# Conditioned GRU, hash-routed expert layer and two further recurrent layers

A Trainium2 kernel in raw Bass, and a series of changes to it. Each change is traced through the code, then its result is given.

The kernel keeps the whole sequence of 64 steps in `xs` and updates it in place through three phases: a gated recurrence with a token shift, 16 experts of 512 slots each, and two further recurrent layers. The tensor engine multiplies into eight PSUM banks that each phase assigns anew; the scalar engine applies activations and rounds most of the high halves of split operands, and the vector engine makes most of the low halves and the elementwise state updates. The sync engine streams inputs, weights, expert rows and results, while the pool engine adds, scatters rows to their expert slots and gathers them back. Steps are handled in pairs, unrolled at both ends and looped with `Fori` between. Semaphores whose counts follow the step, pair or expert number order most hand-overs between engines.

## The inputs

The reference program's inputs, by name, type and shape:

~~~text
x: float32 [128, 64, 256]
cond_1024: float32 [128, 256]
itok_BxS_2_50255: int32 [128, 64]
L0_cond_W_z: float32 [256, 256]
L0_cond_U_z: float32 [256, 256]
L0_cond_C_z: float32 [256, 256]
L0_cond_b_z: float32 [256]
L0_cond_W_r: float32 [256, 256]
L0_cond_U_r: float32 [256, 256]
L0_cond_C_r: float32 [256, 256]
L0_cond_b_r: float32 [256]
L0_cond_W: float32 [256, 256]
L0_cond_U: float32 [256, 256]
L0_cond_C: float32 [256, 256]
L0_cond_b: float32 [256]
L1_cond_time_maa_k: float32 [256]
L1_cond_time_maa_r: float32 [256]
L1_cond_w_recept: float32 [256, 256]
L1_cond_w_key: float32 [16, 256, 512]
L1_cond_w_value: float32 [16, 512, 256]
L2_cond_W: float32 [256, 512]
L2_cond_b: float32 [256]
L2_cond_alpha: float32 [256]
L3_cond_Wx: float32 [256, 256]
L3_cond_Wh: float32 [256, 256]
L3_cond_b: float32 [256]
~~~

## The kernel

This version passes the check below. Parts that the changes do not touch are left out, as marked.

~~~python
import numpy as np
from contextlib import ExitStack
import concourse.bass as bass
import concourse.mybir as mybir
F32 = mybir.dt.float32
F32R = mybir.dt.float32r
I32 = mybir.dt.int32
ALU = mybir.AluOpType
ACT = mybir.ActivationFunctionType
AX = mybir.AxisListType
P = 128
B, T, D = 128, 64, 256
K = D // P
W = K * B
NP = T // 2
E, F = 16, 512
C = B * T // E
FT = F // P
ST = C // P
NSLOT = E * C
HASH = 5099 % E
NVEC = 8
V_BZ, V_BR, V_BH, V_MK, V_MR, V_B2, V_AL, V_B3 = range(NVEC)
C_R, C_Z, C_H = range(3)
U_R, U_Z, U_H, L2_H, L3_H = range(5)
S_R, S_Z, S_H, S_REC, S_L2, S_L3 = range(6)
HI, LO = 0, 1
AHEAD = 4
EARLY = 2
def wait_past(eng, sem, count):
    if not isinstance(count, int) or count > 0:
        eng.wait_ge(sem, count)
def exists(m, end=NP, start=0):
    return not isinstance(m, int) or start <= m < end
def build(nc, x, cond, ids, cmats, mats, smats, vecs, w_key, w_value, out, rows, yrows):
    with ExitStack() as ctx:
        scope = [ctx]
        def sb(name, shape, dt=F32):
            return scope[0].enter_context(nc.sbuf_tensor(name, shape, dt))
        def sem(name):
            return ctx.enter_context(nc.semaphore(name))
        bank = [ctx.enter_context(nc.psum_tensor(f"bank{i}", [P, 512], F32)) for i in range(8)]
        def pair_of(bk):
            return bk[:, :].rearrange("p (o s b) -> p o s b", o=K, s=2)
        xs = sb("xs", [P, (T + 1) * W])
        wm = sb("wm", [P, 5, K, D])
        wr = sb("wr", [P, 6, 2, K, D], F32R)
        vec = sb("vec", [P, NVEC, K])
        leak_t = sb("leak_t", [P, W])
        ident = sb("ident", [P, P])
        slot_i = sb("slot_i", [P, T], I32)
        idx = sb("idx", [P, 4], I32)
        wkv = sb("wkv", [P, 2, 2, K * F])
        ein = sb("ein", [P, 2, ST, D])
        rr = sb("rr", [P, 2, 2 * W])
        dx2 = sb("dx2", [P, 2 * W])
        xr = sb("xr", [P, 2 * W])
        xrs = sb("xrs", [P, 2, 2, K, B], F32R)
        with ExitStack() as phase:
            scope[0] = phase
            wc = sb("wc", [P, 3, K, D])
            zeros = sb("zeros", [P, D])
            warm = sb("warm", [P, 1])
            onehot = sb("onehot", [P, E, T])
            eidx = sb("eidx", [P, E, T])
            carry = sb("carry", [P, E * T])
            count = sb("count", [P, E * T])
            total, before = sb("total", [P, E]), sb("before", [P, E])
            lower = sb("lower", [P, P])
# ... lines 70 to 72 left out
        wkr = sb("wkr", [P, 2, 2, K, F], F32R)
        wvr = sb("wvr", [P, 2, 2, FT, D], F32R)
        with ExitStack() as phase:
            scope[0] = phase
# ... lines 77 to 79 left out
            h = sb("h", [P, 2, W])
            rg = sb("rg", [P, K, B])
            zg = sb("zg", [P, K, B])
            hh = sb("hh", [P, K, B])
            wh = sb("wh", [P, W])
            dx = sb("dx", [P, 2, W])
            xk = sb("xk", [P, W])
            row = sb("row", [P, 4, D])
        with ExitStack() as phase:
            scope[0] = phase
            einr = sb("einr", [P, 2, K, C], F32R)
            hrel = sb("hrel", [P, 2, C])
            hsq = sb("hsq", [P, C])
            hidr = sb("hidr", [P, 2, FT, C], F32R)
            yo = sb("yo", [P, 2, ST, D])
        with ExitStack() as phase:
            scope[0] = phase
            yrow = sb("yrow", [P, 4, D])
            x2s = sb("x2s", [P, 2, 2, K, B], F32R)
            x3s = sb("x3s", [P, 2, 2, K, B], F32R)
            h2 = sb("h2", [P, 2, W])
            h3 = sb("h3", [P, 4, W])
            g2 = sb("g2", [P, W])
            gz, pre, hl = sb("gz", [P, W]), sb("pre", [P, W]), sb("hl", [P, W])
        x0_in, x_in, c_in, id_in = sem("x0_in"), sem("x_in"), sem("c_in"), sem("id_in")
        cm_in = [sem(f"cm_in_{g}") for g in "rzh"]
        um_in, ws_in, wrest_in = sem("um_in"), sem("ws_in"), sem("wrest_in")
        zfill, zeros_set = sem("zfill"), sem("zeros_set")
        consts, const_step, warmed = sem("consts"), sem("const_step"), sem("warmed")
        leak_ready = sem("leak_ready")
        route_step = sem("route_step")
        total_ready, before_mm, slots_ready = sem("total_ready"), sem("before_mm"), sem("slots_ready")
        v_mm, v_ready = sem("v_mm"), sem("v_ready")
        ws_hi, ws_lo = sem("ws_hi"), sem("ws_lo")
        x_hi, x_lo = sem("x_hi"), sem("x_lo")
# ... lines 115 to 142 left out
        FIRST = 4
        row_slots = range(4)
        def loads_of(n):
            if isinstance(n, int) and n < FIRST:
                return 16
            return (n - (FIRST - 2)) * 16
        ZPARTS = 4
        ZR = NSLOT // ZPARTS
        def at(t):
            return bass.ds(t * W + W, W)
        def pair(n, before=0):
            return bass.ds(n * 2 * W + (1 - before) * W, 2 * W)
        def half(k):
            return slice(k * B, (k + 1) * B)
        def split_of(tile):
            return lambda c, k: tile[:, c, :, k, :]
        block = ctx.enter_context(nc.Block())
        @block.sync
        def _(sp):
            sp.dma_start(xs[:, 0:W], cond).then_inc(c_in, 16)
            sp.dma_start(vec[:, :, :], vecs).then_inc(c_in, 16)
            sp.dma_start(xs[:, pair(0)], x[:, 0:2 * W]).then_inc(x0_in, 16)
            sp.dma_start(wsrc[:, 0:3, :, :], smats[:, 0:3, :, :]).then_inc(ws_in, 16)
            sp.dma_start(wm[:, U_R:U_H + 1, :, :], mats[:, U_R:U_H + 1, :, :]).then_inc(um_in, 16)
            sp.dma_start(xs[:, W + 2 * W:W + FIRST * 2 * W], x[:, 2 * W:FIRST * 2 * W]).then_inc(x_in, 16)
            sp.wait_ge(zeros_set, 1)
            for i in range(ZPARTS):
                sp.dma_start(rows[i * ZR:(i + 1) * ZR, :].rearrange("(p s) d -> p s d", p=P),
                             zeros[:, :].unsqueeze(1).broadcast_to([P, ZR // P, D])).then_inc(zfill, 16)
            sp.dma_start(yrows[NSLOT:NSLOT + 1, :], zeros[0:1, :]).then_inc(zfill, 16)
            with sp.Fori(FIRST, NP) as n:
                sp.wait_ge(x_in, loads_of(n) - 16)
                sp.dma_start(xs[:, pair(n)], x[:, bass.ds(n * 2 * W, 2 * W)]).then_inc(x_in, 16)
            sp.dma_start(wsrc[:, 3:6, :, :], smats[:, 3:6, :, :]).then_inc(wrest_in, 16)
            sp.dma_start(wm[:, L2_H:L3_H + 1, :, :], mats[:, L2_H:L3_H + 1, :, :]).then_inc(wrest_in, 16)
            def load_kv(e, u):
                sp.dma_start(wkv[:, u, 0, :], w_key[:, bass.ds(e * K * F, K * F)]).then_inc(kv_in[u], 16)
                sp.dma_start(wkv[:, u, 1, :], w_value[:, bass.ds(e * FT * D, FT * D)]).then_inc(kv_in[u], 16)
            def load_rows(e, u):
                sp.dma_start(ein[:, u, :, :],
                             rows[bass.ds(e * C, C), :].rearrange("(s p) d -> p s d", p=P)).then_inc(ein_in[u], 16)
            def store(e, u):
                sp.wait_ge(o_ready, (e + 1) * 2)
                sp.dma_start(yrows[bass.ds(e * C, C), :].rearrange("(s p) d -> p s d", p=P),
                             yo[:, u, :, :]).then_inc(y_out[u], 16)
            load_kv(0, 0)
            load_kv(1, 1)
            for u in row_slots:
                sp.wait_ge(scat[u], 16 * (T // 4))
            load_rows(0, 0)
            load_rows(1, 1)
            with sp.Fori(1, E // 2) as n:
                for u in range(2):
                    sp.wait_ge(w_lo, (2 * n + u - 1) * 2)
                    load_kv(2 * n + u, u)
                    sp.wait_ge(einT_mm, (2 * n + u - 1) * K)
                    load_rows(2 * n + u, u)
                    store(2 * n + u - 2, u)
            for e in range(E - 2, E):
                store(e, e % 2)
            with sp.Fori(0, NP) as n:
                sp.wait_ge(out_ready, n + 1)
                sp.dma_start(out[:, bass.ds(n * 2 * W, 2 * W)], xs[:, pair(n)]).then_inc(stored, 16)
            sp.wait_ge(stored, 16 * NP)
        @block.tensor
        def _(pe):
            gates = [bank[0:2], bank[2:4], bank[4:6]]
            MISC, TR = bank[6], bank[7]
            def prod32(dst, w, rhs, start):
                for o in range(K):
                    for k in range(K):
                        mm = pe.matmul(dst(o), w[:, k, o * P:(o + 1) * P], rhs(k),
                                       start=start and o == 0 and k == 0, stop=k == K - 1, skip_group_check=True)
                return mm
            def receptance(n, bk):
                pe.wait_ge(xr_lo, n + 1)
                wait_past(pe, rec_sig, n)
                prod_split(bk, S_REC, split_of(xrs)).then_inc(rec_mm, 1)
            def prod_split(bk, m, rhs, first=0, last=6 * K):
                passes = [(o, k, a, b) for o in range(K) for k in range(K) for a, b in ((HI, HI), (HI, LO), (LO, HI))]
                for o, k, a, b in passes[first:last]:
                    mm = pe.matmul(pair_of(bk)[:, o, :, :], wr[:, m, a, k, o * P:(o + 1) * P], rhs(b, k),
                                   start=(o, k, a, b) == (0, 0, HI, HI), stop=False, skip_group_check=True)
                return mm
            def step_of(bk, s):
                return lambda o: pair_of(bk)[:, o, s, :]
            pe.wait_ge(c_in, 32)
            for g, m in enumerate((C_R, C_Z, C_H)):
                pe.wait_ge(cm_in[m], 16)
                prod32(lambda o: gates[g][1][:, half(o)], wc[:, m, :, :], lambda k: xs[:, half(k)], True).then_inc(v_mm, 1)
                if g == 0:
                    pe.wait_ge(consts, 4)
                    pe.wait_ge(total_ready, 1)
                    pe.matmul(MISC[:, 0:E], lower[:, :], total[:, :], start=True, stop=True).then_inc(before_mm, 1)
            def turn_rows(t):
                pe.wait_ge(xk_ready, t + 1)
                wait_past(pe, row_ready, t)
                for k in range(K):
                    mm = pe.transpose(TR[:, k * P:(k + 1) * P], xk[:, half(k)], ident[:, :])
                mm.then_inc(tr_mm, 1)
            def pair_a(n, q):
# ... lines 244 to 284 left out
            TT, HB, OB = bank[0:2], bank[2:4], bank[4:8]
            def turn_in(e, u, n):
                pe.wait_ge(ein_in[u], (n + 1) * 16)
                wait_past(pe, ein_lo, e * K)
                for k in range(K):
                    for s in range(ST):
                        mm = pe.transpose(TT[k][:, s * P:(s + 1) * P], ein[:, u, s, k * P:(k + 1) * P], ident[:, :])
                    mm.then_inc(einT_mm, 1)
            def hidden(e, u):
                pe.wait_ge(ein_lo, (e + 1) * K)
                pe.wait_ge(w_lo, e * 2 + 1)
                for f in range(FT):
                    wait_past(pe, rel_ready, e * FT + f - 1)
                    for k in range(K):
                        for a, b in ((HI, HI), (HI, LO), (LO, HI)):
                            mm = pe.matmul(HB[f % 2][:, :], wkr[:, u, a, k, f * P:(f + 1) * P], einr[:, b, k, :],
                                           start=k == 0 and (a, b) == (HI, HI), stop=k == K - 1 and a == LO)
                    mm.then_inc(h_mm, 1)
            def project(e, u):
                pe.wait_ge(w_lo, (e + 1) * 2)
                wait_past(pe, o_ready, (e - 1) * 2)
                for f in range(FT):
                    pe.wait_ge(hid_lo, e * FT + f + 1)
                    for s in range(ST):
                        for a, b in ((HI, HI), (HI, LO), (LO, HI)):
                            mm = pe.matmul(OB[2 * u + s // 2][:, (s % 2) * D:(s % 2 + 1) * D],
                                           hidr[:, a, f, s * P:(s + 1) * P], wvr[:, u, b, f, :],
                                           start=f == 0 and s % 2 == 0 and (a, b) == (HI, HI),
                                           stop=f == FT - 1 and a == LO, skip_group_check=True)
                mm.then_inc(o_mm, 1)
            def experts(i, last=False):
                for u in range(2):
                    hidden(2 * i + u, u)
                    if not (last and u):
                        turn_in(2 * i + u + 1, 1 - u, i + u)
                    project(2 * i + u, u)
            receptance(1, MISC)
            turn_in(0, 0, 0)
            pe.wait_ge(rec_sig, EARLY)
            experts(0)
            with pe.Fori(1, E // 2 - 1) as i:
                experts(i)
            experts(E // 2 - 1, last=True)
            G, Q, REC, Y = bank[0:2], bank[2:4], bank[4], bank[6:8]
            def turn_y(n, q, count):
                wait_past(pe, ry_ready, n - 1)
                for s in range(2):
                    pe.wait_ge(gath[2 * q + s], count * 16)
                    for k in range(K):
                        mm = pe.transpose(Y[q][:, s * W + k * B:s * W + (k + 1) * B],
                                          yrow[:, 2 * q + s, k * P:(k + 1) * P], ident[:, :])
                mm.then_inc(yT_mm, 1)
            def proj2(n, q):
                pe.wait_ge(x2_lo, n + 1)
                prod_split(G[q], S_L2, split_of(x2s)).then_inc(x2_used, 1)
            def proj3(n, q):
                pe.wait_ge(x3_lo, n + 1)
                prod_split(Q[q], S_L3, split_of(x3s)).then_inc(x3_used, 1)
            def step3(t, q, s):
                pe.wait_ge(h3_ready, t + 1)
                prod32(step_of(Q[q], s), wm[:, L3_H, :, :], lambda k: h3[:, (2 * q + s - 1) % 4, half(k)], False).then_inc(p3_mm, 1)
            def step2(t, q, s):
                pe.wait_ge(h2_ready, t + 1)
                prod32(step_of(G[q], s), wm[:, L2_H, :, :], lambda k: h2[:, 1 - s, half(k)], False).then_inc(g_mm, 1)
            def pair_c(n, q, i):
                if exists(n):
                    step2(2 * n, q, 0)
                if exists(n + 1):
                    proj2(n + 1, 1 - q)
                if exists(n + 3):
                    turn_y(n + 3, 1 - q, i + 2 + q)
                if exists(n - 2):
                    step3(2 * n - 3, q, 1)
                if exists(n):
                    step2(2 * n + 1, q, 1)
                if exists(n - 1):
                    proj3(n - 1, 1 - q)
                if exists(n + 3, start=EARLY + 1):
                    receptance(n + 3, REC)
                if exists(n - 1):
                    step3(2 * n - 2, 1 - q, 0)
            pe.wait_ge(o_ready, E * 2)
            receptance(EARLY, REC)
            for n in range(-AHEAD, 4):
                pair_c(n, n % 2, n // 2)
            with pe.Fori(2, NP // 2 - 2) as i:
                pair_c(2 * i, 0, i)
                pair_c(2 * i + 1, 1, i)
            for n in range(NP - AHEAD, NP + 2):
                pair_c(n, n % 2, n // 2)
        @block.scalar
        def _(act):
            def own_wait():
                act.wait_ge(zeros_set, 1)
            act.dma_start(id_i[:, :], ids).then_inc(id_in, 16)
            for m in (C_R, C_Z, C_H):
                act.dma_start(wc[:, m, :, :], cmats[:, m, :, :]).then_inc(cm_in[m], 16)
            act.wait_ge(zeros_set, 1)
            act.activation(warm[:, :], zeros[:, 0:1], ACT.Sigmoid).then_inc(warmed, 1)
            gates = [bank[0:2], bank[2:4], bank[4:6]]
            MISC, TR = bank[6], bank[7]
            def split_matrix(m):
                act.activation(wr[:, m, HI, :, :], wsrc[:, m, :, :], ACT.Copy).then_inc(ws_hi, 1)
            def split_x(n, q):
                own_wait()
                if isinstance(n, int) and n == 0:
                    act.wait_ge(x0_in, 16)
                else:
                    act.wait_ge(x_in, loads_of(n))
                wait_past(act, proj_mm[2], n - 1)
                act.activation(xsp[:, q, HI, :, :, :].rearrange("p s k b -> p (s k b)"),
                               xs[:, pair(n)], ACT.Copy).then_inc(x_hi, 1)
            def row_out(t, u, sent):
                act.wait_ge(tr_mm, t + 1)
                wait_past(act, scat[u], sent * 16)
                act.activation(row[:, u, :], TR[:, 0:D], ACT.Copy).then_inc(row_ready, 1)
            def split_first(j):
                if j == 0:
                    act.wait_ge(slots_ready, 1)
                    act.wait_ge(zfill, 16 * (ZPARTS + 1))
                    act.wait_ge(kv_in[0], 32)
                act.activation((wkr, wvr)[j][:, 0, HI, :, :].rearrange("p a b -> p (a b)"), wkv[:, 0, j, :], ACT.Copy)\
                   .then_inc(w_hi, 1)
            def high_xr(n):
                act.wait_ge(xr_ready, n + 1)
                wait_past(act, rec_mm, n)
                act.activation(xrs[:, HI, :, :, :].rearrange("p s k b -> p (s k b)"), xr[:, :], ACT.Copy)\
                   .then_inc(xr_hi, 1)
            def receptance(n, q, bk):
                act.wait_ge(rec_mm, n + 1)
                act.activation(rr[:, q, :].rearrange("p (s k b) -> p k s b", s=2, k=K), pair_of(bk), ACT.Sigmoid)\
                   .then_inc(rec_sig, 1)
            def spare(t):
                if t == T - 8:
                    act.wait_ge(wrest_in, 32)
                if T - 8 <= t < T - 5:
                    split_matrix(3 + t - (T - 8))
                if t == T - 5:
                    split_first(0)
                if t == T - 4:
                    high_xr(0)
                if t == T - 3:
                    split_first(1)
                if t == T - 1:
                    receptance(0, 0, MISC)
                    high_xr(1)
# ... lines 431 to 462 left out
            for n in range(NP - 4, NP):
                pair_a(n, n % 2, n // 2)
            row_out(T - 1, 3, T // 4 - 1)
            receptance(1, 1, MISC)
            high_xr(2)
            TT, HB, OB = bank[0:2], bank[2:4], bank[4:8]
            def split_in(e):
                for k in range(K):
                    act.wait_ge(einT_mm, e * K + k + 1)
                    if k == 0:
                        wait_past(act, h_mm, e * FT)
                    act.activation(einr[:, HI, k, :], TT[k][:, :], ACT.Copy).then_inc(ein_hi, 1)
            def expert(e, u, sent, last=False):
                for f in range(FT):
                    act.wait_ge(h_mm, e * FT + f + 1)
                    wait_past(act, sq_ready, e * FT + f - 1)
                    act.activation(hrel[:, f % 2, :], HB[f % 2][:, :], ACT.Relu).then_inc(rel_ready, 1)
                if not last:
                    split_in(e + 1)
                act.wait_ge(o_mm, e + 1)
                wait_past(act, y_out[u], sent * 16)
                for j in range(2):
                    act.activation(yo[:, u, 2 * j:2 * j + 2, :].rearrange("p s d -> p (s d)"),
                                   OB[2 * u + j][:, :], ACT.Copy).then_inc(o_ready, 1)
            split_in(0)
            expert(0, 0, 0)
            expert(1, 1, 0)
            with act.Fori(1, E // 2 - 1) as i:
                expert(2 * i, 0, i)
                expert(2 * i + 1, 1, i)
            expert(E - 2, 0, E // 2 - 1)
            expert(E - 1, 1, E // 2 - 1, last=True)
            G, Q, REC = bank[0:2], bank[2:4], bank[4]
            def flat(t, c):
                return t[:, c, :, :, :].rearrange("p s k b -> p (s k b)")
            def high_x2(n):
                own_wait()
                act.wait_ge(x2_ready, n + 1)
                wait_past(act, x2_used, n)
                act.activation(flat(x2s, HI), xs[:, pair(n)], ACT.Copy).then_inc(x2_hi, 1)
            def high_x3(n):
                own_wait()
                act.wait_ge(x3_ready, 2 * n + 2)
                wait_past(act, x3_used, n)
                act.activation(flat(x3s, HI), xs[:, pair(n)], ACT.Copy).then_inc(x3_hi, 1)
            def gate2(t, q, s):
                act.wait_ge(g_mm, t + 1)
                for k in range(K):
                    a = act.activation(g2[:, half(k)], pair_of(G[q])[:, k, s, :], ACT.Sigmoid,
                                       bias=vec[:, V_B2, k:k + 1])
                a.then_inc(g_sig, 1)
            def state2(t, s):
                act.wait_ge(pre_ready, t + 1)
                act.activation(h2[:, s, :], pre[:, :], ACT.Tanh).then_inc(h2_ready, 1)
            def state3(t, q, s, n):
                act.wait_ge(p3_mm, t + 1)
                wait_past(act, out_ready, n - 1)
                for k in range(K):
                    a = act.activation(h3[:, 2 * q + s, half(k)], pair_of(Q[q])[:, k, s, :], ACT.Tanh,
                                       bias=vec[:, V_B3, k:k + 1])
                a.then_inc(h3_ready, 1)
            def pair_c(n, q):
                if exists(n - 1):
                    high_x3(n - 1)
                if exists(n):
                    gate2(2 * n, q, 0)
                if exists(n - 2):
                    state3(2 * n - 4, q, 0, n - 2)
                if exists(n):
                    state2(2 * n, 0)
                if exists(n + 3, start=AHEAD - 1):
                    high_xr(n + 3)
                if exists(n - 2):
                    state3(2 * n - 3, q, 1, n - 2)
                if exists(n):
                    gate2(2 * n + 1, q, 1)
                if exists(n + 2):
                    high_x2(n + 2)
                if exists(n):
                    state2(2 * n + 1, 1)
                if exists(n + 3, start=EARLY):
                    receptance(n + 3, 1 - q, REC)
# ... lines 545 to 552 left out
        def _(dve):
            gates = [bank[0:2], bank[2:4], bank[4:6]]
            MISC = bank[6]
            dve.memset(zeros[:, :], 0.0).then_inc(zeros_set, 1)
            dve.memset(h[:, 0, :], 0.0).then_inc(h_ready, 1)
            chain = [0]
            def link(ins):
                chain[0] += 1
                ins.then_inc(route_step, 1)
                dve.wait_ge(route_step, chain[0])
# ... lines 563 to 577 left out
            def place(part):
                count3 = count[:, :].rearrange("p (e t) -> p e t", t=T)
                if part == 0:
                    dve.wait_ge(before_mm, 1)
                    link(dve.tensor_copy(before[:, :], MISC[:, 0:E]))
                    link(dve.tensor_tensor(count3, count3, before[:, :].unsqueeze(2).broadcast_to([P, E, T]),
                                           ALU.add))
                if part == 1:
                    link(dve.tensor_tensor(count3, count3, onehot[:, :, :], ALU.mult))
                if part == 2:
                    link(dve.tensor_reduce(pos[:, :], count3.rearrange("p e t -> p t e"), AX.X, ALU.add))
                if part == 3:
                    link(dve.tensor_single_scalar(keep[:, :], pos[:, :], float(C), ALU.is_le))
                    link(dve.tensor_scalar(slot_f[:, :], ef[:, :], float(C), float(-1 - NSLOT), ALU.mult, ALU.add))
                    link(dve.tensor_tensor(slot_f[:, :], slot_f[:, :], pos[:, :], ALU.add))
                    link(dve.tensor_tensor(slot_f[:, :], slot_f[:, :], keep[:, :], ALU.mult))
                    dve.tensor_scalar(slot_i[:, :], slot_f[:, :], float(NSLOT), None, ALU.add)\
                       .then_inc(slots_ready, 1)
            def low(dst, src, high, done):
                dve.tensor_tensor(dst, src, high.bitcast(F32), ALU.subtract).then_inc(done, 1)
            def low_matrix(m):
                dve.wait_ge(ws_hi, m + 1)
                low(wr[:, m, LO, :, :], wsrc[:, m, :, :], wr[:, m, HI, :, :], ws_lo)
            def low_x(n, q):
                dve.wait_ge(x_hi, n + 1)
                f = [xsp[:, q, c, :, :, :].rearrange("p s k b -> p (s k b)") for c in (HI, LO)]
                low(f[LO], xs[:, pair(n)], f[HI], x_lo)
# ... lines 605 to 609 left out
            def add_cond(g, n, q):
                if isinstance(n, int) and n == 0:
                    dve.wait_ge(v_ready, g + 1)
                dve.wait_ge(proj_mm[g], n + 1)
                bk = gates[g][q]
                dve.tensor_tensor(bk[:, :], bk[:, :], v2[:, g, :, :, :].rearrange("p k s b -> p (k s b)"),
                                  ALU.add).then_inc(cond_in[g], 1)
            for g in range(3):
                add_cond(g, 0, 0)
            low_x(1, 1)
            def mix(t, u):
                dve.wait_ge(dx_ready, t + 1)
                wait_past(dve, tr_mm, t)
                for k in range(K):
                    a = dve.scalar_tensor_tensor(xk[:, half(k)], dx[:, u, half(k)], vec[:, V_MK, k:k + 1],
                                                 xs[:, bass.ds(t * W + W + k * B, B)], ALU.mult, ALU.add)
                a.then_inc(xk_ready, 1)
            def low_first(j):
                part = [(wkr, wvr)[j][:, 0, c, :, :].rearrange("p a b -> p (a b)") for c in (HI, LO)]
                dve.wait_ge(w_hi, j + 1)
                low(part[LO], wkv[:, 0, j, :], part[HI], w_lo)
            def mix_r(n):
                dve.wait_ge(dx2_ready, n + 1)
                wait_past(dve, xr_lo, n)
                xr3, dx3 = (v[:, :].rearrange("p (s k b) -> p s k b", s=2, k=K) for v in (xr, dx2))
                x3 = xs[:, pair(n)].rearrange("p (s k b) -> p s k b", s=2, k=K)
                for k in range(K):
                    a = dve.scalar_tensor_tensor(xr3[:, :, k, :], dx3[:, :, k, :], vec[:, V_MR, k:k + 1],
                                                 x3[:, :, k, :], ALU.mult, ALU.add)
                a.then_inc(xr_ready, 1)
            def low_xr(n):
                dve.wait_ge(xr_hi, n + 1)
                f = [xrs[:, c, :, :, :].rearrange("p s k b -> p (s k b)") for c in (HI, LO)]
                low(f[LO], xr[:, :], f[HI], xr_lo)
            def spare(t):
                if t < 3:
                    place(t + 1)
                if t == 4:
                    dve.tensor_scalar(leak_t[:, :].rearrange("p (k b) -> p k b", k=K),
                                      vec[:, V_AL, :].unsqueeze(2).broadcast_to([P, K, B]), -1.0, 1.0,
                                      ALU.mult, ALU.add).then_inc(leak_ready, 1)
                if T - 8 <= t < T - 5:
                    low_matrix(3 + t - (T - 8))
                if t == T - 5:
                    mix_r(0)
                if t == T - 4:
                    low_first(0)
                if t == T - 3:
                    low_xr(0)
                if t == T - 2:
                    mix_r(1)
                    low_first(1)
            def pair_a(n, q):
                for s in range(2):
# ... lines 664 to 667 left out
                    dve.wait_ge(r_sig, t + 1)
                    dve.tensor_tensor(r, r, hp, ALU.mult).then_inc(rh_ready, 1)
                    dve.wait_ge(z_sig, t + 1)
                    dve.scalar_tensor_tensor(wh[:, :], z, 1.0, hp, ALU.subtract, ALU.mult).then_inc(wh_ready, 1)
                    if exists(t - 1, end=T):
                        mix(t - 1, 1 - s)
                    dve.wait_ge(c_tanh, t + 1)
                    dve.tensor_tensor(c, z, c, ALU.mult).then_inc(ph_ready, 1)
                    dve.wait_ge(wh_ready, t + 1)
                    dve.wait_ge(ph_ready, t + 1)
# ... lines 678 to 697 left out
            dve.wait_ge(h_ready, t + 2)
            dve.tensor_tensor(xs[:, at(t)], xs[:, at(t)], h[:, 0, :], ALU.add).then_inc(x1_ready, 1)
            dve.wait_ge(x1_ready, t + 1)
            dve.wait_ge(xk_ready, t - 1)
            dve.tensor_tensor(dx[:, 1, :], xs[:, at(t - 1)], xs[:, at(t)], ALU.subtract).then_inc(dx_ready, 1)
            mix(t, 1)
            low_xr(1)
            mix_r(2)
            low_xr(2)
            mix_r(3)
            TT = bank[0:2]
            def low_in(e):
                for k in range(K):
                    dve.wait_ge(ein_hi, e * K + k + 1)
                    low(einr[:, LO, k, :], TT[k][:, :], einr[:, HI, k, :], ein_lo)
            def expert(e, last=False):
                for f in range(FT):
                    dve.wait_ge(rel_ready, e * FT + f + 1)
                    if f == 0:
                        wait_past(dve, o_mm, e)
                    sq = hsq[:, :]
                    wait_past(dve, hid_lo, e * FT + f)
                    dve.tensor_tensor(sq, hrel[:, f % 2, :], hrel[:, f % 2, :], ALU.mult).then_inc(sq_ready, 1)
                    dve.wait_ge(sq_ready, e * FT + f + 1)
                    dve.tensor_copy(hidr[:, HI, f, :], sq).then_inc(hid_hi, 1)
                    dve.wait_ge(hid_hi, e * FT + f + 1)
                    low(hidr[:, LO, f, :], sq, hidr[:, HI, f, :], hid_lo)
                if not last:
                    low_in(e + 1)
            low_in(0)
            expert(0)
            with dve.Fori(1, E - 1) as e:
                expert(e)
            expert(E - 1, last=True)
            Y = bank[6:8]
            dve.wait_ge(y_out[0], 16 * (E // 2))
            dve.wait_ge(y_out[1], 16 * (E // 2))
            dve.tensor_copy(h2[:, 1, :], xs[:, 0:W]).then_inc(h2_ready, 1)
            dve.tensor_copy(h3[:, 3, :], xs[:, 0:W]).then_inc(h3_ready, 1)
            def flat(t, c):
                return t[:, c, :, :, :].rearrange("p s k b -> p (s k b)")
            def gate_y(n, q):
                dve.wait_ge(yT_mm, n + 1)
                dve.wait_ge(rec_sig, n + 1)
                dve.tensor_tensor(rr[:, q, :], Y[q][:, :], rr[:, q, :], ALU.mult).then_inc(ry_ready, 1)
            def low_x2(n):
                dve.wait_ge(x2_hi, n + 1)
                low(flat(x2s, LO), xs[:, pair(n)], flat(x2s, HI), x2_lo)
            def low_x3(n):
                dve.wait_ge(x3_hi, n + 1)
                low(flat(x3s, LO), xs[:, pair(n)], flat(x3s, HI), x3_lo)
            def decay(t, s):
                dve.wait_ge(h2_ready, t + 1)
                dve.tensor_tensor(hl[:, :], h2[:, 1 - s, :], leak_t[:, :], ALU.mult).then_inc(hl_ready, 1)
            def inner(t):
                dve.wait_ge(g_sig, t + 1)
                dve.tensor_tensor(gz[:, :], g2[:, :], xs[:, at(t)], ALU.mult).then_inc(gz_ready, 1)
                dve.wait_ge(gz_ready, t + 1)
                dve.wait_ge(hl_ready, t + 1)
                dve.tensor_tensor(pre[:, :], gz[:, :], hl[:, :], ALU.add).then_inc(pre_ready, 1)
            def add_h2(t, s):
                dve.wait_ge(h2_ready, t + 2)
                dve.tensor_tensor(xs[:, at(t)], xs[:, at(t)], h2[:, s, :], ALU.add).then_inc(x3_ready, 1)
            def pair_c(n, q):
                if exists(n - 1):
                    low_x3(n - 1)
                if exists(n):
                    inner(2 * n)
                if exists(n + 2):
                    gate_y(n + 2, q)
                if isinstance(n, int) and n + 2 == 0:
                    dve.wait_ge(ry_ready, 1)
                    dve.tensor_tensor(xs[:, pair(0)], xs[:, pair(0)], rr[:, 0, :], ALU.add).then_inc(x2_ready, 1)
                if exists(n):
                    add_h2(2 * n, 0)
                    decay(2 * n + 1, 1)
                if exists(n + 3, start=AHEAD - 1):
                    low_xr(n + 3)
                if exists(n + 4, start=AHEAD):
                    mix_r(n + 4)
                if exists(n):
                    inner(2 * n + 1)
                if exists(n + 2):
                    low_x2(n + 2)
                if exists(n):
                    add_h2(2 * n + 1, 1)
                if exists(n + 1):
                    decay(2 * n + 2, 0)
# ... lines 786 to 793 left out
        def _(pool):
            def own_wait():
                pool.wait_ge(zeros_set, 1)
            pool.iota(eidx[:, :, :], [[1, E], [0, T]], base=0, channel_multiplier=0,
                      allow_small_or_imprecise_dtypes=True).then_inc(consts, 1)
            pool.memset(carry[:, :], 1.0).then_inc(const_step, 1)
            pool.memset(lower[:, :], 1.0).then_inc(const_step, 1)
            pool.memset(ident[:, :], 0.0).then_inc(const_step, 1)
            pool.wait_ge(const_step, 3)
            carry3 = carry[:, :].rearrange("p (e t) -> p e t", t=T)
# ... lines 804 to 810 left out
            def step_a(t, u):
                own_wait()
                pool.wait_ge(h_ready, t + 2)
                pool.tensor_tensor(xs[:, at(t)], xs[:, at(t)], h[:, 1 - u, :], ALU.add).then_inc(x1_ready, 1)
                own_wait()
                pool.wait_ge(x1_ready, t + 1)
                wait_past(pool, xk_ready, t - 1)
                pool.tensor_tensor(dx[:, u, :], xs[:, at(t - 1)], xs[:, at(t)], ALU.subtract).then_inc(dx_ready, 1)
            def scatter(t, u, sent):
                wait_past(pool, scat[u], sent * 16)
                pool.tensor_copy(idx[:, u:u + 1], slot_i[:, bass.ds(t, 1)]).then_inc(idx_ready, 1)
                pool.wait_ge(idx_ready, t + 1)
                pool.wait_ge(row_ready, t + 1)
                pool.sem_inc(pool_paced, 1)
                pool.indirect_dma_start(rows, bass.IndirectOffsetOnAxis(idx[:, u:u + 1], axis=0), row[:, u, :], None,
                                        bounds_check=last_slot, oob_is_err=False).then_inc(scat[u], 16)
            def deltas(n):
                wait_past(pool, xr_ready, n)
                own_wait()
                pool.tensor_tensor(dx2[:, :], xs[:, pair(n, before=1)], xs[:, pair(n)], ALU.subtract)\
                    .then_inc(dx2_ready, 1)
            def pair_a(n, q, i):
                for s in range(2):
                    t = 2 * n + s
                    if exists(t, end=T - 1):
                        step_a(t, s)
                    if isinstance(t, int) and t == 1:
                        pool.wait_ge(slots_ready, 1)
                        pool.wait_ge(zfill, 16 * (ZPARTS + 1))
                    if exists(t - 1, end=T):
                        scatter(t - 1, (2 * q + s - 1) % 4, i - 1 if q == s == 0 else i)
                    if isinstance(t, int) and t == T - 8:
                        deltas(0)
                    if isinstance(t, int) and t == T - 3:
                        deltas(1)
            for n in range(4):
                pair_a(n, n % 2, n // 2)
            with pool.Fori(2, NP // 2 - 2) as i:
                pair_a(2 * i, 0, i)
                pair_a(2 * i + 1, 1, i)
            for n in range(NP - 4, NP):
                pair_a(n, n % 2, n // 2)
            scatter(T - 1, 3, T // 4 - 1)
            for n in range(EARLY, AHEAD):
                deltas(n)
            def split_weights(e, u, n):
                pool.wait_ge(kv_in[u], (n + 1) * 32)
                wait_past(pool, o_mm, e - 1)
                for j, wide in enumerate((wkr, wvr)):
                    part = [wide[:, u, c, :, :].rearrange("p a b -> p (a b)") for c in (HI, LO)]
                    pool.sem_inc(pool_paced, 1)
                    pool.tensor_copy(part[HI], wkv[:, u, j, :]).then_inc(w_hi, 1)
                    pool.wait_ge(w_hi, e * 2 + j + 1)
                    pool.tensor_tensor(part[LO], wkv[:, u, j, :], part[HI].bitcast(F32), ALU.subtract).then_inc(w_lo, 1)
            pool.wait_ge(w_lo, 2)
            split_weights(1, 1, 0)
# ... lines 867 to 869 left out
            def gather(n, q, s, done):
                t, u = 2 * n + s, 2 * q + s
                wait_past(pool, gath[u], done * 16)
                wait_past(pool, yT_mm, n - 1)
                pool.tensor_copy(idx[:, u:u + 1], slot_i[:, bass.ds(t, 1)]).then_inc(idy_ready, 1)
                pool.wait_ge(idy_ready, t + 1)
                pool.sem_inc(pool_paced, 1)
                pool.indirect_dma_start(yrow[:, u, :], None, yrows, bass.IndirectOffsetOnAxis(idx[:, u:u + 1], axis=0),
                                        bounds_check=zero_row, oob_is_err=False).then_inc(gath[u], 16)
            def add_y(n, q):
                pool.wait_ge(ry_ready, n + 1)
                if exists(n + 1):
                    pool.wait_ge(dx2_ready, n + 2)
                pool.sem_inc(pool_paced, 1)
                pool.tensor_tensor(xs[:, pair(n)], xs[:, pair(n)], rr[:, q, :], ALU.add).then_inc(x2_ready, 1)
            def add_h3(n, q):
                own_wait()
                pool.wait_ge(h3_ready, 2 * n + 3)
                pool.tensor_tensor(xs[:, pair(n)], xs[:, pair(n)],
                                   h3[:, 2 * q:2 * q + 2, :].rearrange("p s w -> p (s w)"), ALU.add)\
                    .then_inc(out_ready, 1)
            def pair_c(n, q, i):
                if exists(n + 4, start=AHEAD):
                    deltas(n + 4)
                if exists(n + 2, start=1):
                    add_y(n + 2, q)
                if exists(n + 4):
                    for s in range(2):
                        gather(n + 4, q, s, i + 2)
                if exists(n - 2):
                    add_h3(n - 2, q)
# ... lines 901 to 909 left out
def _halves(a):
    return a.reshape(K, P, -1).transpose(1, 0, 2)
def kernel(x, cond_1024, itok_BxS_2_50255, L0_cond_W_z, L0_cond_U_z, L0_cond_C_z, L0_cond_b_z, L0_cond_W_r,
# ... lines 913 to 937 left out
    args = [nc.dram_tensor(n, v.shape, mybir.dt.from_np(v.dtype), kind="ExternalInput").ap() for n, v in laid.items()]
    out = nc.dram_tensor("out", (P, T * W), F32, kind="ExternalOutput").ap()
    rows = nc.dram_tensor("rows", (NSLOT, D), F32, kind="Internal").ap()
    yrows = nc.dram_tensor("yrows", (NSLOT + 1, D), F32, kind="Internal").ap()
# ... lines 942 to 946 left out
~~~

## The check

Each version is built for the chip and then run in the instruction-level simulator with its race detector on. The run must end, and the outputs must be finite and agree with the reference within bounds. A version can fail by a data race (a PSUM bank conflict among them), a semaphore race, a deadlock, NaN or inf, wrong values, a read of memory that it has not written, or a refusal by the build. The simulator fills memory that was never written with NaN and refuses most reads of bytes that still belong to an earlier tile.

## Change 1, to the kernel above

~~~diff
--- before.py
+++ after.py
@@ -46,7 +46,6 @@
         wm = sb("wm", [P, 5, K, D])
         wr = sb("wr", [P, 6, 2, K, D], F32R)
         vec = sb("vec", [P, NVEC, K])
-        leak_t = sb("leak_t", [P, W])
         ident = sb("ident", [P, P])
         slot_i = sb("slot_i", [P, T], I32)
         idx = sb("idx", [P, 4], I32)
@@ -89,7 +88,7 @@
             scope[0] = phase
             einr = sb("einr", [P, 2, K, C], F32R)
             hrel = sb("hrel", [P, 2, C])
-            hsq = sb("hsq", [P, C])
+            hsq = sb("hsq", [P, 2, C])
             hidr = sb("hidr", [P, 2, FT, C], F32R)
             yo = sb("yo", [P, 2, ST, D])
         with ExitStack() as phase:
@@ -99,6 +98,7 @@
             x3s = sb("x3s", [P, 2, 2, K, B], F32R)
             h2 = sb("h2", [P, 2, W])
             h3 = sb("h3", [P, 4, W])
+            leak_t = sb("leak_t", [P, W])
             g2 = sb("g2", [P, W])
             gz, pre, hl = sb("gz", [P, W]), sb("pre", [P, W]), sb("hl", [P, W])
         x0_in, x_in, c_in, id_in = sem("x0_in"), sem("x_in"), sem("c_in"), sem("id_in")
@@ -226,6 +226,11 @@
                 return mm
             def step_of(bk, s):
                 return lambda o: pair_of(bk)[:, o, s, :]
+            def keep_warm(count, w):
+                for _ in range(count):
+                    pe.matmul(bank[5][:, 0:P], w[:, 0:P], w[:, 0:P], start=True, stop=True)
+            pe.wait_ge(zeros_set, 1)
+            keep_warm(9, zeros)
             pe.wait_ge(c_in, 32)
             for g, m in enumerate((C_R, C_Z, C_H)):
                 pe.wait_ge(cm_in[m], 16)
@@ -319,6 +324,7 @@
                         turn_in(2 * i + u + 1, 1 - u, i + u)
                     project(2 * i + u, u)
             receptance(1, MISC)
+            keep_warm(15, ident)
             turn_in(0, 0, 0)
             pe.wait_ge(rec_sig, EARLY)
             experts(0)
@@ -365,7 +371,10 @@
                     step3(2 * n - 2, 1 - q, 0)
             pe.wait_ge(o_ready, E * 2)
             receptance(EARLY, REC)
+            keep_warm(20, ident)
             for n in range(-AHEAD, 4):
+                if n == -1:
+                    keep_warm(7, ident)
                 pair_c(n, n % 2, n // 2)
             with pe.Fori(2, NP // 2 - 2) as i:
                 pair_c(2 * i, 0, i)
@@ -472,11 +481,17 @@
                     if k == 0:
                         wait_past(act, h_mm, e * FT)
                     act.activation(einr[:, HI, k, :], TT[k][:, :], ACT.Copy).then_inc(ein_hi, 1)
+            def high_sq(e, f):
+                act.wait_ge(sq_ready, e * FT + f + 1)
+                act.activation(hidr[:, HI, f, :], hsq[:, f % 2, :], ACT.Copy).then_inc(hid_hi, 1)
             def expert(e, u, sent, last=False):
                 for f in range(FT):
                     act.wait_ge(h_mm, e * FT + f + 1)
                     wait_past(act, sq_ready, e * FT + f - 1)
                     act.activation(hrel[:, f % 2, :], HB[f % 2][:, :], ACT.Relu).then_inc(rel_ready, 1)
+                    if f > 0:
+                        high_sq(e, f - 1)
+                high_sq(e, FT - 1)
                 if not last:
                     split_in(e + 1)
                 act.wait_ge(o_mm, e + 1)
@@ -644,10 +659,6 @@
             def spare(t):
                 if t < 3:
                     place(t + 1)
-                if t == 4:
-                    dve.tensor_scalar(leak_t[:, :].rearrange("p (k b) -> p k b", k=K),
-                                      vec[:, V_AL, :].unsqueeze(2).broadcast_to([P, K, B]), -1.0, 1.0,
-                                      ALU.mult, ALU.add).then_inc(leak_ready, 1)
                 if T - 8 <= t < T - 5:
                     low_matrix(3 + t - (T - 8))
                 if t == T - 5:
@@ -710,18 +721,20 @@
                 for k in range(K):
                     dve.wait_ge(ein_hi, e * K + k + 1)
                     low(einr[:, LO, k, :], TT[k][:, :], einr[:, HI, k, :], ein_lo)
+            def low_sq(e, f):
+                dve.wait_ge(hid_hi, e * FT + f + 1)
+                low(hidr[:, LO, f, :], hsq[:, f % 2, :], hidr[:, HI, f, :], hid_lo)
             def expert(e, last=False):
                 for f in range(FT):
                     dve.wait_ge(rel_ready, e * FT + f + 1)
                     if f == 0:
                         wait_past(dve, o_mm, e)
-                    sq = hsq[:, :]
-                    wait_past(dve, hid_lo, e * FT + f)
-                    dve.tensor_tensor(sq, hrel[:, f % 2, :], hrel[:, f % 2, :], ALU.mult).then_inc(sq_ready, 1)
-                    dve.wait_ge(sq_ready, e * FT + f + 1)
-                    dve.tensor_copy(hidr[:, HI, f, :], sq).then_inc(hid_hi, 1)
-                    dve.wait_ge(hid_hi, e * FT + f + 1)
-                    low(hidr[:, LO, f, :], sq, hidr[:, HI, f, :], hid_lo)
+                    wait_past(dve, hid_lo, e * FT + f - 1)
+                    dve.tensor_tensor(hsq[:, f % 2, :], hrel[:, f % 2, :], hrel[:, f % 2, :], ALU.mult)\
+                       .then_inc(sq_ready, 1)
+                    if f > 0:
+                        low_sq(e, f - 1)
+                low_sq(e, FT - 1)
                 if not last:
                     low_in(e + 1)
             low_in(0)
@@ -732,6 +745,9 @@
             Y = bank[6:8]
             dve.wait_ge(y_out[0], 16 * (E // 2))
             dve.wait_ge(y_out[1], 16 * (E // 2))
+            dve.tensor_scalar(leak_t[:, :].rearrange("p (k b) -> p k b", k=K),
+                              vec[:, V_AL, :].unsqueeze(2).broadcast_to([P, K, B]), -1.0, 1.0,
+                              ALU.mult, ALU.add).then_inc(leak_ready, 1)
             dve.tensor_copy(h2[:, 1, :], xs[:, 0:W]).then_inc(h2_ready, 1)
             dve.tensor_copy(h3[:, 3, :], xs[:, 0:W]).then_inc(h3_ready, 1)
             def flat(t, c):
@@ -834,11 +850,14 @@
                     t = 2 * n + s
                     if exists(t, end=T - 1):
                         step_a(t, s)
-                    if isinstance(t, int) and t == 1:
+                    if isinstance(t, int) and t < 3:
+                        continue
+                    if isinstance(t, int) and t == 3:
                         pool.wait_ge(slots_ready, 1)
                         pool.wait_ge(zfill, 16 * (ZPARTS + 1))
-                    if exists(t - 1, end=T):
-                        scatter(t - 1, (2 * q + s - 1) % 4, i - 1 if q == s == 0 else i)
+                        scatter(0, 0, 0)
+                        scatter(1, 1, 0)
+                    scatter(t - 1, (2 * q + s - 1) % 4, i - 1 if q == s == 0 else i)
                     if isinstance(t, int) and t == T - 8:
                         deltas(0)
                     if isinstance(t, int) and t == T - 3:
~~~

`leak_t` moves to the last phase, the high half of `hidr` moves to the scalar engine with a two-slot `hsq`, `keep_warm` matmuls are added, and the first scatters are delayed. Two things are to be checked: whether each `keep_warm` write to `bank[5]` is ordered against its other users, and whether `sq_ready`, `hid_hi` and `hid_lo` protect each reuse of `hsq` and `hidr`.

`keep_warm` writes `bank[5][:, 0:P]`. The 9 calls on `zeros` follow `zeros_set`; the next writer is `prod32` for g = 2 on the same engine, and its first matmul has `start`. The 15 calls follow `receptance(1, MISC)`, which waits for `xr_lo` at 2. The vector engine issues `low_xr(1)` only after passing `dve.wait_ge(c_tanh, t + 1)` for t = 63, so the last candidate has left the bank; `project` then restarts it at s = 2. The 20 and the 7 follow `pe.wait_ge(o_ready, E * 2)`, and the last phase assigns banks 0 to 4, 6 and 7.

Let g = 4e + f. The square into `hsq[:, f % 2, :]` waits for `hid_lo` at g - 1, so `low_sq` of g - 2 has read the slot; that had waited for `hid_hi` at g - 1, so `high_sq` has read it too. For `hidr`, the square at f = 0 waits for `o_mm` at e, behind `project` of e - 1, and `high_sq(e, 0)` needs that square's `sq_ready`. Relu f precedes `high_sq` of f - 1, and square f precedes `low_sq` of f - 1, so no circle forms. `leak_t` is written after both full `y_out` waits, when the expert phase's tiles are done with, and scatters 0 to 2 run in order at t = 3, before row 4 can wait on `scat[0]`.

Verdict: it passes the check.

Result: the version passed the check.

## Change 2, to the kernel above

~~~diff
--- before.py
+++ after.py
@@ -387,10 +387,7 @@
                 act.activation(wr[:, m, HI, :, :], wsrc[:, m, :, :], ACT.Copy).then_inc(ws_hi, 1)
             def split_x(n, q):
                 own_wait()
-                if isinstance(n, int) and n == 0:
-                    act.wait_ge(x0_in, 16)
-                else:
-                    act.wait_ge(x_in, loads_of(n))
+                act.wait_ge(x_in, loads_of(n))
                 wait_past(act, proj_mm[2], n - 1)
                 act.activation(xsp[:, q, HI, :, :, :].rearrange("p s k b -> p (s k b)"),
                                xs[:, pair(n)], ACT.Copy).then_inc(x_hi, 1)
~~~

`split_x` now waits on `x_in` for `loads_of(n)` for every pair, and its separate wait on `x0_in` for pair 0 is removed. Two things are to be checked: whether `x_in` reaching 16 proves that the DMA into `xs[:, pair(0)]` has landed, and whether later accesses to that pair, such as those in `low_x` and `step_a`, are ordered after that DMA.

The first 16 on `x_in` come from the load of pairs 1 to 3, since the next load on that semaphore, at n = 4, first waits for `loads_of(4) - 16` = 16. The load of pair 0 is issued earlier on the same sync queue. Both loads have 128 partitions as their slowest dimension, so each is spread over k = 16 engines. The Trainium skill's DMA page says that an engine consumes descriptors in ring order and that its semaphore increment lands only after every earlier write from that engine. Sixteen on `x_in` therefore means sixteen engines have each finished their share of pair 0, and `split_x` at n = 0 reads landed data.

`low_x` for pair 0 waits for `x_hi` at 1, which the activation in `split_x` gives after that wait. `low_x(1, 1)` waits for `x_hi` at 2 and stands ahead of the vector engine's steps. `step_a` at t = 0 waits for `h_ready` at 2: the memset of `h[:, 0, :]` gives 1, and step 0, behind `low_x(1, 1)`, gives the other. Its in-place add to the pair comes after the load.

Verdict: it passes the check.

Result: the version passed the check.

## Change 3, to the kernel above

~~~diff
--- before.py
+++ after.py
@@ -732,6 +732,9 @@
             Y = bank[6:8]
             dve.wait_ge(y_out[0], 16 * (E // 2))
             dve.wait_ge(y_out[1], 16 * (E // 2))
+            dve.tensor_scalar(leak_t[:, :].rearrange("p (k b) -> p k b", k=K),
+                              vec[:, V_AL, :].unsqueeze(2).broadcast_to([P, K, B]), -1.0, 1.0,
+                              ALU.mult, ALU.add).then_inc(leak_ready, 1)
             dve.tensor_copy(h2[:, 1, :], xs[:, 0:W]).then_inc(h2_ready, 1)
             dve.tensor_copy(h3[:, 3, :], xs[:, 0:W]).then_inc(h3_ready, 1)
             def flat(t, c):
@@ -834,11 +837,14 @@
                     t = 2 * n + s
                     if exists(t, end=T - 1):
                         step_a(t, s)
-                    if isinstance(t, int) and t == 1:
+                    if isinstance(t, int) and t < 3:
+                        continue
+                    if isinstance(t, int) and t == 3:
                         pool.wait_ge(slots_ready, 1)
                         pool.wait_ge(zfill, 16 * (ZPARTS + 1))
-                    if exists(t - 1, end=T):
-                        scatter(t - 1, (2 * q + s - 1) % 4, i - 1 if q == s == 0 else i)
+                        scatter(0, 0, 0)
+                        scatter(1, 1, 0)
+                    scatter(t - 1, (2 * q + s - 1) % 4, i - 1 if q == s == 0 else i)
                     if isinstance(t, int) and t == T - 8:
                         deltas(0)
                     if isinstance(t, int) and t == T - 3:
~~~

A second computation of `leak_t`, with its own `leak_ready` increment, is added before the last phase, and the first two scatters are deferred to step 3. Two things are to be checked: whether the wait on `h2_ready` in `decay` covers the second write of `leak_t`, and whether the deferred `scatter` calls keep the order and counts that `idx_ready`, `row_ready` and `scat` require.

`leak_ready` already receives 1 from the write in `spare`, so a count of 1 says nothing of the second write. Two `tensor_copy` instructions on the vector engine follow that write, and the one into `h2[:, 1, :]` gives `h2_ready` its first count. `decay(0, 0)`, issued from `pair_c` at n = -1, waits for `h2_ready` at 1. The Trainium skill's VectorE page says that one intervening operation removes the stale read after a same-engine write. Both writes also compute 1 minus the same `vec[:, V_AL, :]`.

At t = 3 the pool runs `scatter(0, 0, 0)`, `scatter(1, 1, 0)` and then `scatter(2, 2, 0)`, so `idx_ready` still rises to t + 1 in order. With 2 to 62 from the steps and 63 after them, there are 64 scatters, 16 per slot, as the sync wait on `scat[u]` requires. The waits on `slots_ready` and `zfill` still precede the first.

Rows 0 to 2 need `step_a` 0 to 2 from the pool, issued before. Row 4, the first to wait on `scat[0]`, needs `dx_ready` from `step_a(4)`, which the pool issues after `scatter(0, 0, 0)`. No circle forms.

Verdict: it passes the check.

Result: the version passed the check.

## Change 4, on top of change 1

~~~diff
--- before.py
+++ after.py
@@ -324,7 +324,6 @@
                         turn_in(2 * i + u + 1, 1 - u, i + u)
                     project(2 * i + u, u)
             receptance(1, MISC)
-            keep_warm(15, ident)
             turn_in(0, 0, 0)
             pe.wait_ge(rec_sig, EARLY)
             experts(0)
~~~

The 15 `keep_warm` matmuls on `ident` between `receptance(1, MISC)` and `turn_in(0, 0, 0)` are removed. Two things are to be checked: whether every semaphore count and ordering around `turn_in` and `experts(0)` holds without those matmuls, and whether the first `project` matmul on `bank[5]` starts its own accumulation regardless of what the bank held.

`keep_warm` contains neither a wait nor a `then_inc`, so removing 15 matmuls takes no count from any semaphore. `receptance(1, MISC)` still waits for `xr_lo` at 2, behind the vector engine's wait on `r_sig` for step 63, before `turn_in(0, 0, 0)` reuses banks 0 and 1. `turn_in` has its own wait for `ein_in[0]` at 16. `pe.wait_ge(rec_sig, EARLY)` still holds `experts(0)` until the scalar engine has read both results from `MISC`, which is bank 6, and `hidden` keeps its waits for `ein_lo` at 2 and `w_lo` at 1.

Bank 5 is `OB[1]`, written by `project(0, 0)` at s = 2 and s = 3. At f = 0, s = 2 the pass (HI, HI) has `start`. The Trainium skill's PSUM page says that such a matmul clears the written-bits of the whole 2 KiB bank over the quadrants written, here all four. It overwrites columns 0 to 255; s = 3 finds clear bits in 256 to 511 and overwrites there. Later passes and f = 1 to 3 add. Whatever the recurrence left in the bank, no old value enters the sum.

Verdict: it passes the check.

Result: the version passed the check.
